# A change to a kernel

A Trainium2 kernel in raw Bass. Each change is traced through the code before it is run; then its result is given, and at the end why.

## The inputs

From the reference program:

~~~python
kernel_name = 'mk_vit_tower_postln_d1_tok_img768_r4_138674'
~~~

The reference program's inputs, by name, type and shape:

~~~text
x: float32 [8, 3, 512, 192]
L0_tok_freq_bands: float32 [6]
L0_tok_W: float32 [192, 6912]
L0_attn_w_qkv: float32 [576, 192]
L0_attn_b_qkv: float32 [576]
L0_attn_w_proj: float32 [192, 192]
L0_attn_b_proj: float32 [192]
L0_ffn_gate_w: float32 [8, 192]
L0_ffn_w13: float32 [8, 1024, 192]
L0_ffn_w2: float32 [8, 192, 512]
L0_ffn_norm_w: float32 [8, 192]
~~~

## The kernel

This version passes the check below. Parts that the changes do not touch are left out, as marked.

~~~python
from contextlib import ExitStack
import concourse.bass as bass
from concourse import mybir
F32 = mybir.dt.float32
F32R = mybir.dt.float32r
U32 = mybir.dt.uint32
ALU = mybir.AluOpType
ACT = mybir.ActivationFunctionType
AX = mybir.AxisListType
P = 128
BATCHES = 8
SEQ = 512
TILES = SEQ // P
TOKENS = BATCHES * SEQ
D = 192
HALF = D // 2
VALUES = 3 * D
BANDS = 6
XCHUNKS = 5
ANGLES = 4 * BANDS + BANDS // 2
KTILES = 2 * ANGLES
HEADS, HD = 12, 16
GROUPS = 6
# ... lines 24 to 28 left out
NOWHERE = 1 << 20
ROUND = 12582912.0
TWO_PI = 6.283185
# ... lines 32 to 45 stand in the diff
    n = ANGLES - A_FIRST
# ... lines 47 to 60 stand in the diff
    buf = nc.dram_tensor("slot_rows", (SLOTS, ROW), F32).ap()
    ybuf = nc.dram_tensor("pick_out", (TOKENS * TOPK, D), F32).ap()
    h1d = nc.dram_tensor("h1_rows", (BATCHES, P, TILES * D), F32).ap()
    with ExitStack() as keep:
        sb = lambda name, shape: keep.enter_context(nc.sbuf_tensor(name, shape, F32))
# ... lines 66 to 73 left out
def tok_attention(nc, x, fband, wtok, wqkv, wproj, gate, consts, spread, buf, ybuf, h1d, cst, gap_all, kept_all):
    with ExitStack() as ctx:
        sb = lambda name, shape, dt=F32: ctx.enter_context(nc.sbuf_tensor(name, shape, dt))
        ps = lambda name, shape: ctx.enter_context(nc.psum_tensor(name, shape, F32))
        sem = lambda name: ctx.enter_context(nc.semaphore(name))
        wk = sb("wk", [P, KTILES, D])
        fb = sb("fb", [P, 9])
        xt = sb("xt", [P, XCHUNKS, SEQ])
        turn = sb("turn", [P, RING_T, SEQ])
        frac = sb("frac", [P, RING_T, SEQ])
        feat = sb("feat", [P, RING_F, SEQ])
        h = sb("h", [P, TILES, D])
        hres = sb("hres", [P, TILES, D])
        hTh = sb("hTh", [P, 2, SEQ], F32R)
        hTl = sb("hTl", [HALF, 2, SEQ], F32R)
        h1T = sb("h1T", [HALF, 2, SEQ])
        wqh = sb("wqh", [HALF + 1, 2, 3 * D], F32R)
        wql = sb("wql", [HALF + 1, 2, 3 * D], F32R)
        spr = sb("spr", [HALF, 2, 3, 2, HALF], F32R)
        high = sb("high", [HALF, 2, 2, SEQ], F32R)
        low = sb("low", [HALF, 2, 2, SEQ], F32R)
# ... lines 95 to 101 stand in the diff
        wp = sb("wp", [P, QUADS, D])
        r = sb("r", [P, TILES, D])
        stats = sb("stats", [P, TILES, 6])
        mv = sb("mv", [P, TILES, 2])
        rstd = sb("rstd", [P, TILES])
        h1 = sb("h1", [P, TILES, D])
# ... lines 108 to 117 left out
        both = sb("both", [P, TILES, E])
# ... lines 119 to 122 left out
        base = sb("base", [P, TILES * TOPK])
        far = sb("far", [P, TILES * TOPK])
        sidx_f = sb("sidx_f", [P, TILES * TOPK])
# ... lines 126 to 133 stand in the diff
        x_in = [sem(f"x_in{c}") for c in range(XCHUNKS)]
        fills = sem("fills")
        filled = sem("filled")
        preset = sem("preset")
# ... lines 138 to 140 left out
        h_in, hres_in = sem("h_in"), sem("hres_in")
        full = sem("full")
        left = [sem(f"left{j}") for j in range(2)]
        parts_in = sem("parts_in")
# ... lines 145 to 151 stand in the diff
        h1_in, h1_saved, z_free = sem("h1_in"), sem("h1_saved"), sem("z_free")
        ss_in, rz_in = sem("ss_in"), sem("rz_in")
        picks_in, z_in = sem("picks_in"), sem("z_in")
# ... lines 155 to 160 left out
        ident = cst[:, C_ID:C_ID + P]
        wq_raw = z[0:HALF + 1, :, :, :].rearrange("p t k d -> p (t k d)")[:, 0:6 * D].rearrange("p (h n) -> p h n", h=2)
        spread_raw = [b[0:HALF, :, :].rearrange("p t d -> p (t d)")[:, 0:6 * HALF] for b in (r, h1)]
        block = ctx.enter_context(nc.Block())
        def following(make, bt, nxt):
            def ahead(a):
                if bt is not None and a + RING_T < ANGLES:
                    make(bt, a + RING_T)
                elif nxt is not None:
                    make(nxt, a + RING_T - ANGLES)
            return ahead
        def heads(u, s):
            return kx[0:HALF, 4 * u:4 * u + 4, :].rearrange("p (g s) n -> p g s n", s=2)[:, :, s, :]
        raw = tokacc[0:HALF, :, :].rearrange("p (g t) n -> p g (t n)", g=2)
        def filled_up(eng, i, u):
            p, n = place(i, u)
            eng.wait_ge(full, 2 * n + p + 1)
            return pair[p]
        def has_left(eng, i, u):
            p, n = place(i, u)
            eng.wait_ge(left[p], n + 2)
        @block.sync
        def _(sp):
# ... lines 184 to 198 left out
            for j in range(SLOTS // P // 20):
                sp.dma_start(rows[:, j * n:(j + 1) * n],
                             pr[:, :, :, :].rearrange("p a b s -> p (a b s)")[:, 0:n]).then_inc(filled, 16)
            rows = ybuf.rearrange("(p s) d -> p (s d)", p=P)
            n = QUADS * SEQ
            for j in range(8):
                sp.dma_start(rows[:, j * n:(j + 1) * n],
                             osb[:, :, :].rearrange("p q s -> p (q s)")).then_inc(filled, 16)
            def load_x(bt):
                for c in range(XCHUNKS):
                    last = min(6 * (c + 1), ANGLES)
                    sp.wait_ge(turn_in, (bt - 1) * ANGLES + last)
                    sp.wait_ge(frac_in, (bt - 1) * ANGLES + last)
                    sp.dma_start(xt[:, c, :], x[bass.ds(bt, 1), :, c, :].rearrange("a p s -> (a p) s")).then_inc(x_in[c], 16)
            def save_h1(j):
                sp.wait_ge(h1_in, j + 1)
                sp.dma_start(h1d[bass.ds(j, 1)].rearrange("a p n -> (a p) n"),
                             h1[:, :, :].rearrange("p t d -> p (t d)")).then_inc(h1_saved, 16)
# ... lines 217 to 224 left out
        def _(dve):
            def band(a):
                return (a // BANDS, a % BANDS) if a < 4 * BANDS else (4, BANDS + a - 4 * BANDS)
            def turns(bt, a):
# ... lines 229 to 233 left out
                nc.vector.tensor_scalar(turn[:, a % RING_T, :], xt[:, c, :], fb[:, f:f + 1], ROUND,
                                        ALU.mult, ALU.add).then_inc(turn_in, 1)
            def angle(bt, a):
# ... lines 237 to 239 left out
                dve.wait_ge(turn_in, bt * ANGLES + a + 1)
                dve.wait_ge(frac_in, bt * ANGLES + a + 1)
                nc.vector.scalar_tensor_tensor(out=frac[:, s, :], in0=turn[:, s, :], scalar=ROUND,
                                               in1=frac[:, s, :], op0=ALU.subtract,
                                               op1=ALU.subtract).then_inc(sine_arg, 1)
                if a + 1 < ANGLES:
                    turns(bt, a + 1)
# ... lines 247 to 256 stand in the diff
                    nc.vector.tensor_copy(high[:, 1, :, :], raw).then_inc(khigh_in, 1)
                dve.wait_ge(khigh_in if w else qhigh_in, bt + 1)
                nc.vector.tensor_tensor(low[:, w, :, :], raw, high[:, w, :, :].bitcast(F32),
                                        ALU.subtract).then_inc(low_in, 1)
            def normalise(i, q):
                dve.wait_ge(osb_in, i * QUADS + q + 1)
                dve.sem_inc(alone, 1)
                nc.vector.stream_shuffle(den[:, :], osb[:, q, :], [16 + m % 16 for m in range(32)]).then_inc(norm_step, 1)
                dve.wait_ge(norm_step, i * NORM_STEPS + 2 * q + 1)
                nc.vector.reciprocal(den[:, :], den[:, :]).then_inc(norm_step, 1)
                dve.wait_ge(norm_step, i * NORM_STEPS + 2 * q + 2)
                nc.vector.tensor_tensor(osb[:, q, :], osb[:, q, :], den[:, :], ALU.mult).then_inc(onorm_in, 1)
                dve.wait_ge(onorm_in, i * QUADS + q + 1)
            def tail(j, i, u0, ahead):
# ... lines 271 to 276 left out
                p = filled_up(dve, i, u0)
                dve.wait_ge(hres_in, j + 1)
                nc.vector.tensor_tensor(r[:, :, :], p[:, :, :].rearrange("p b (t n) -> p (b t) n", n=256)[:, :, 0:D],
                                        hres[:, :, :], ALU.add).then_inc(left[place(i, u0)[0]], 1)
                has_left(dve, i, u0)
# ... lines 282 to 292 left out
                for t in range(TILES):
                    last = nc.vector.tensor_scalar(h1[:, t, :], r[:, t, :], mv[:, t, 0:1], rstd[:, t:t + 1],
                                                   ALU.subtract, ALU.mult)
                last.then_inc(h1_in, 1)
                p = filled_up(dve, i, u0 + 1)
                nc.vector.tensor_copy(h1T[:, :, :], p[0:HALF, :, :]).then_inc(left[place(i, u0 + 1)[0]], 1)
# ... lines 299 to 302 left out
                for t in range(TILES):
                    nc.vector.tensor_scalar(z[:, t, :, 0:D], h1[:, t, :].unsqueeze(1).to_broadcast([P, TOPK, D]),
                                            rz[:, t:t + 1], 2.0, ALU.mult, ALU.mult)
# ... lines 306 to 308 left out
                step(nc.vector.tensor_scalar(dst[:, :], dst[:, :], float(SEQ * TOPK), None, ALU.add))
                p = filled_up(dve, i, u0 + 2)
                nc.vector.tensor_copy(lg[:, :, :], p[:, 0, 0:TILES * E].rearrange("p (t e) -> p t e", e=E)
                                      ).then_inc(left[place(i, u0 + 2)[0]], 1)
                has_left(dve, i, u0 + 2)
# ... lines 314 to 322 left out
                step(nc.vector.tensor_tensor(gap_all[:, bass.ds(j * TILES, TILES)],
                                             mx8[:, :, 1], mx8[:, :, 0], ALU.subtract))
                after_step()
                step(nc.vector.tensor_tensor(
                    oh[:, :, :], cst[:, C_IOTA:C_IOTA + E].unsqueeze(1).to_broadcast([P, TILES * TOPK, E]),
                    idx[:, :].unsqueeze(2).to_broadcast([P, TILES * TOPK, E]), ALU.is_equal))
# ... lines 329 to 338 left out
                p = filled_up(dve, i, u0 + 3)
                nc.vector.tensor_copy(posx[:, :, :], p[:, 0, 0:TILES * E].rearrange("p (t e) -> p t e", e=E)
                                      ).then_inc(left[place(i, u0 + 3)[0]], 1)
                has_left(dve, i, u0 + 3)
                step(nc.vector.tensor_copy(run[:, 0, :], run[:, TILES, :]))
                step(nc.vector.tensor_tensor(
                    sel[:, :, :].rearrange("p (t k) e -> p t k e", k=TOPK), ohk,
                    posx[:, :, :].unsqueeze(2).to_broadcast([P, TILES, TOPK, E]), ALU.mult))
                step(nc.vector.tensor_scalar(base[:, :], idx[:, :], float(CAP), None, ALU.mult))
                after_step()
                step(nc.vector.tensor_reduce(pos[:, :], sel[:, :, :], AX.X, ALU.add))
                after_step()
                step(nc.vector.tensor_scalar(far[:, :], pos[:, :], float(CAP), float(SLOTS), ALU.is_ge, ALU.mult))
# ... lines 352 to 361 left out
            def attention(i, bt, nxt, has_tail=True):
                ahead = following(angle, bt, nxt)
                for u in range(QS, P_UNITS):
                    if u < KS and (u - QS) % 2:
                        p = filled_up(dve, i, u)
                        nc.vector.tensor_copy(qx[0:HALF, 2 * (u - QS):2 * (u - QS) + 2, :], p[0:HALF, :, :]
                                              ).then_inc(left[place(i, u)[0]], 1)
                    if u >= KS:
                        p = filled_up(dve, i, u)
                        dve.wait_ge(kx_in, i * 3 + u - KS + 1)
                        nc.vector.tensor_scalar(heads(u - KS, 1), p[0:HALF, :, :], cst[0:HALF, C_MASK + 1:C_MASK + 2],
                                                None, ALU.mult).then_inc(left[place(i, u)[0]], 1)
                    if u == QS + 1 and has_tail:
                        normalise(i - 1, QUADS - 1)
                    for a in P_ANGLES.get(u, []):
                        ahead(a)
                if has_tail:
                    tail(i - 1, i, P_UNITS, ahead)
                else:
# ... lines 381 to 404 stand in the diff
            dve.wait_ge(fills, 2)
            nc.vector.memset(pr[:, :, :, :].rearrange("p a b s -> p (a b s)")[:, 0:20 * ROW]
                             .rearrange("p (s d) -> p s d", d=ROW)[:, :, D].bitcast(U32), NOWHERE).then_inc(fills, 1)
            dve.sem_inc(left[0], 1)
            dve.sem_inc(left[1], 1)
            dve.sem_inc(h1_saved, 16)
            dve.wait_ge(fband_in, 16)
            for a in range(ANGLES):
                angle(0, a)
# ... lines 414 to 420 stand in the diff
                        nc.vector.tensor_copy(hTh[HALF:P, 0, :], cst[HALF:P, C_ONE:C_ONE + 1].to_broadcast([P - HALF, SEQ]))
                        nc.vector.tensor_copy(dst[:, :], cst[:, C_DST:C_DST + TILES * TOPK])
                    hd = a - 8
                    nc.vector.tensor_copy(kx[HALF:P, hd, :],
                                          cst[HALF:P, C_ID + HALF + hd:C_ID + HALF + hd + 1].to_broadcast([P - HALF, SEQ])
                                          ).then_inc(preset, 1)
            dve.wait_ge(parts_in, 1)
            nc.vector.tensor_tensor(wql[:, :, :], wq_raw, wqh[:, :, :].bitcast(F32), ALU.subtract).then_inc(preset, 1)
# ... lines 429 to 436 stand in the diff
            with dve.Fori(1, BATCHES - 2) as i:
                attention(i, i + 1, i + 2)
# ... lines 439 to 445 stand in the diff
                c, f = (a // BANDS, a % BANDS) if a < 4 * BANDS else (4, BANDS + a - 4 * BANDS)
                if a % BANDS == 0:
# ... lines 448 to 450 left out
                nc.scalar.activation(frac[:, a % RING_T, :], xt[:, c, :], ACT.Copy,
                                     scale=fb[:, f:f + 1]).then_inc(frac_in, 1)
            def features(bt, a, more=True):
                s = a % RING_T
                act.wait_ge(sine_arg, bt * ANGLES + a + 1)
                act.wait_ge(feat_free, bt * KTILES + 2 * a + 1)
                nc.scalar.activation(feat[:, 2 * a % RING_F, :], frac[:, s, :], ACT.Sin,
                                     scale=-TWO_PI).then_inc(feat_in, 1)
                act.wait_ge(cosine_arg, bt * ANGLES + a + 1)
                act.wait_ge(feat_free, bt * KTILES + 2 * a + 2)
                nc.scalar.activation(feat[:, (2 * a + 1) % RING_F, :], turn[:, s, :], ACT.Sin,
                                     bias=cst[:, C_HPI:C_HPI + 1], scale=-TWO_PI).then_inc(feat_in, 1)
                if a + RING_T < ANGLES:
                    product(bt, a + RING_T)
                elif more:
                    product(bt + 1, a + RING_T - ANGLES)
            def embedding_leaves(bt):
                act.wait_ge(feat_free, bt * KTILES + KTILES + RING_F)
                if not isinstance(bt, int):
                    act.wait_ge(hres_in, bt)
                elif bt > 0:
                    act.wait_ge(hres_in, bt)
                nc.scalar.activation(h[:, :, :], tokacc[:, :, 0:D], ACT.Copy).then_inc(h_in, 1)
            def tail(j, ahead):
                for a in T_ANGLES[0]:
                    ahead(a)
                act.wait_ge(h1_in, j + 1)
                act.wait_ge(z_free, j + 1)
                for t in range(TILES):
                    last = nc.scalar.activation(z[:, t, 0, 0:D], h1[:, t, :], ACT.Square, accum_out=ss[:, t:t + 1])
                last.then_inc(ss_in, 1)
# ... lines 482 to 500 stand in the diff
                        nc.scalar.activation(qx[0:HALF, 2 * (u - QS):2 * (u - QS) + 2, :], p[0:HALF, :, :], ACT.Copy
                                             ).then_inc(left[place(i, u)[0]], 1)
                    if u >= KS:
                        p = filled_up(act, i, u)
                        nc.scalar.activation(heads(u - KS, 0), p[0:HALF, :, :], ACT.Copy,
                                             scale=cst[0:HALF, C_MASK:C_MASK + 1]).then_inc(kx_in, 1)
                    for a in P_ANGLES.get(u, []):
                        ahead(a)
                if has_tail:
                    tail(i - 1, ahead)
# ... lines 511 to 530 stand in the diff
                        u = ub + 2 * n + j
                        p = filled_up(act, i, u)
                        nc.scalar.activation(pr[:, n % 2, 2 * j:2 * j + 2, :], p[:, :, :], ACT.Exp,
                                             scale=HD ** -0.5).then_inc(left[place(i, u)[0]], 1)
# ... lines 535 to 543 left out
            for a in range(ANGLES):
                features(0, a)
                if a == 12:
                    act.wait_ge(loaded, 16 * 5)
                    nc.scalar.activation(wqh[:, :, :], wq_raw, ACT.Copy).then_inc(parts_in, 1)
                    for w in range(2):
# ... lines 550 to 557 stand in the diff
            act.wait_ge(filled, 16 * 12)
            act.wait_ge(preset, PRESETS)
# ... lines 560 to 564 left out
            tail(BATCHES - 1, following(features, None, None))
        @block.tensor
        def _(pe):
            def embed(bt, a):
# ... lines 569 to 575 stand in the diff
                        last = nc.tensor.matmul(tokacc[:, t, 0:D], feat[:, kt % RING_F, t * P:(t + 1) * P],
                                                wk[:, kt, :], start=(kt == 0 and t % 2 == 0),
                                                stop=(kt == KTILES - 1), skip_group_check=True)
                    last.then_inc(feat_free, 1)
            def pair_free(i, u):
# ... lines 581 to 592 stand in the diff
                p = pair_free(i, u0)
                for t in range(TILES):
                    for q in range(QUADS):
                        last = nc.tensor.matmul(p[:, t // 2, (t % 2) * 256:(t % 2) * 256 + D],
                                                osb[:, q, t * P:(t + 1) * P], wp[:, q, :],
                                                start=(q == 0), stop=(q == QUADS - 1))
                last.then_inc(full, 1)
# ... lines 600 to 606 stand in the diff
                p = pair_free(i, u0 + 2)
                for t in range(TILES):
                    for k in range(2):
                        last = nc.tensor.matmul(p[:, 0, t * E:(t + 1) * E], h1T[:, k, t * P:(t + 1) * P], gw[:, k, :],
                                                start=(k == 0), stop=(k == 1))
                last.then_inc(full, 1)
                for a in T_ANGLES[2]:
                    angle(a)
                pe.wait_ge(picks_in, j + 1)
                p = pair_free(i, u0 + 3)
                nc.tensor.matmul(p[:, 0, 0:TILES * E], cst[:, C_UP:C_UP + P],
                                 both[:, :, :].rearrange("p t e -> p (t e)"), start=True, stop=False)
                nc.tensor.matmul(p[:, 0, 0:TILES * E], cst[:, C_ONE:C_ONE + P],
                                 run[:, 0:TILES, :].rearrange("p t e -> p (t e)"), start=False, stop=True).then_inc(full, 1)
                for a in T_ANGLES[3]:
                    angle(a)
            terms = [(w, hh, k) for w, hh in ((wqh, hTh), (wql, hTh), (wqh, hTl)) for k in range(2)]
            rows_of = lambda hh, k: slice(0, HALF + 1 if k == 0 and hh is hTh else HALF)
            def products(bt, w, steps):
                for n in steps:
# ... lines 627 to 629 left out
                    if n == 0 and w:
                        pe.wait_ge(low_in, 2 * bt + w)
                    cols = slice(w * D + g * HALF, w * D + (g + 1) * HALF)
                    ins = nc.tensor.matmul(raw[:, g, :], ww[rows, k, cols], hh[rows, k, :],
# ... lines 634 to 649 stand in the diff
                    for s in range(2):
                        g = 2 * (u - first) + s
                        nc.tensor.matmul(p[0:HALF, s, :], spr[:, w, g % 3, 0, :], high[:, w, g // 3, :],
# ... lines 653 to 655 left out
                    last.then_inc(full, 1)
                    for a in P_ANGLES.get(u, []):
                        angle(a)
                if has_tail:
                    tail(i - 1, i, P_UNITS, bt)
                else:
                    for a in [a for gap in T_ANGLES for a in gap]:
                        angle(a)
# ... lines 664 to 674 stand in the diff
                    last.then_inc(full, 1)
# ... lines 676 to 689 stand in the diff
                    has_left(pe, i, ub + 2 * n + 1)
# ... lines 691 to 703 stand in the diff
                            hd = 4 * (n // TILES) + 2 * s + m
                            last = nc.tensor.matmul(p[:, m, :], kx[:, hd, t * P:(t + 1) * P], qx[:, hd // 2, :],
                                                    start=True, stop=True)
# ... lines 707 to 712 stand in the diff
            pe.sem_inc(feat_free, RING_F)
            pe.sem_inc(pr_free, 2)
            for a in range(ANGLES):
                embed(0, a)
            pe.wait_ge(loaded, 16 * 5)
            pe.wait_ge(parts_in, 3)
# ... lines 719 to 733 stand in the diff
            def keep_h(i):
                pool.wait_ge(h_in, i + 1)
                pool.sem_inc(alone, 1)
                nc.gpsimd.tensor_copy(hres[:, :, :], h[:, :, :]).then_inc(hres_in, 1)
            def tail(j):
                pool.wait_ge(var_in, j + 1)
                pool.sem_inc(alone, 1)
                nc.gpsimd.tensor_scalar(rstd[:, :], mv[:, :, 1], 1e-5, None, ALU.add).then_inc(pool_step, 1)
                pool.wait_ge(pool_step, j * POOL_STEPS + 1)
                nc.gpsimd.tensor_tensor(rstd[:, :], rstd[:, :], nhalf, ALU.pow).then_inc(rstd_in, 1)
                pool.wait_ge(ss_in, j + 1)
                pool.sem_inc(alone, 1)
                nc.gpsimd.tensor_scalar(rz[:, :], ss[:, :], 4.0 / D, 1e-6, ALU.mult, ALU.add).then_inc(pool_step, 1)
                pool.wait_ge(pool_step, j * POOL_STEPS + 2)
                nc.gpsimd.tensor_tensor(rz[:, :], rz[:, :], nhalf, ALU.pow).then_inc(rz_in, 1)
# ... lines 749 to 764 left out
            with pool.Fori(1, BATCHES) as i:
                tail(i - 1)
                keep_h(i)
                scatter(i - 1)
            tail(BATCHES - 1)
            scatter(BATCHES - 1)
def experts(nc, nw, w13, w2, buf, ybuf, h1d, cst, h1_all, cw, gap_all, kept_all):
# ... lines 772 to 775 left out
    with ExitStack() as ctx:
        sb = lambda name, shape, dt=F32: ctx.enter_context(nc.sbuf_tensor(name, shape, dt))
        ps = lambda name, shape: ctx.enter_context(nc.psum_tensor(name, shape, F32))
        sem = lambda name: ctx.enter_context(nc.semaphore(name))
# ... lines 780 to 799 left out
        psT = [ps(f"psT{s}", [P, 2, GS]) for s in range(2)]
        psG = [ps(f"psG{c}", [P, 2, GS]) for c in range(CH)]
        psY = [ps(f"psY{s}", [P, 2, 256]) for s in range(2)]
# ... lines 803 to 815 left out
        ident = cst[:, C_ID:C_ID + P]
        block = ctx.enter_context(nc.Block())
        def following(ep, m, more):
            return (ep, m + 1) if m + 1 < PG else (ep + 1, 0) if more else None
        @block.sync
        def _(sp):
# ... lines 822 to 832 left out
            def pair(ep, first=False):
# ... lines 834 to 842 left out
            pair(0, first=True)
            with sp.Fori(1, E // 2) as ep:
                weights(ep, 0)
                pair(ep)
        @block.tensor
        def _(pe):
            def turn(ep, m):
                pe.wait_ge(z_got[m % NG], (ep * 2 + m // NG + 1) * 16)
                pe.wait_ge(zl_in, ep * PG + m + 1)
                for k in range(2):
                    for s in range(2):
                        last = nc.tensor.transpose(psT[m % 2][0:HALF, k, s * P:(s + 1) * P],
                                                   zin[m % NG][:, s, k * HALF:(k + 1) * HALF], ident)
# ... lines 856 to 880 left out
            def pair(ep, more, first=False):
                for m in range(PG):
                    nxt = following(ep, m, more)
# ... lines 884 to 891 left out
            pair(0, True, first=True)
            with pe.Fori(1, E // 2 - 1) as ep:
                pair(ep, True)
            pair(E // 2 - 1, False)
            output(E // 2 - 1, PG - 1)
        def pieces(p, scale):
            return [(w13r[p][:, k, :], w13h[p][:, k, :], w13l[p][:, k, :], scale[:, k, :]) for k in range(2)] + \
# ... lines 899 to 901 left out
        def _(act):
            def split(ep, p, x):
                raw, hi, _, scale = pieces(p, (nwp, nwq)[p])[x]
# ... lines 905 to 909 left out
                nc.scalar.activation(hi, raw, ACT.Copy, scale=scale).then_inc(wh_in, 1)
            def group(ep, m):
# ... lines 912 to 914 left out
                nc.scalar.activation(zh[m % 2][:, :, :], psT[m % 2][0:HALF, :, :], ACT.Copy).then_inc(zh_in, 1)
            def high(ep, m, c):
# ... lines 917 to 919 left out
                nc.scalar.activation(ah[m % 2][:, c, :], av[:, c, :], ACT.Copy).then_inc(ah_in, 1)
            def leave(ep, m):
# ... lines 922 to 924 left out
                nc.scalar.activation(ysb[m % 2][:, :, :], psY[m % 2][:, :, 0:D], ACT.Copy).then_inc(y_in, 1)
            def pair(ep, more, first=False):
                for m in range(PG):
                    nxt = following(ep, m, more)
# ... lines 929 to 942 left out
                    if m in SPLITS and (more or not SPLITS[m][0]):
# ... lines 944 to 950 left out
            pair(0, True, first=True)
            with act.Fori(1, E // 2 - 1) as ep:
                pair(ep, True)
            pair(E // 2 - 1, False)
            leave(E // 2 - 1, PG - 1)
        @block.vector
        def _(dve):
# ... lines 958 to 963 left out
            def split(ep, p, x):
                if x == 0:
                    scale_of(ep, p)
                raw, hi, lo, scale = pieces(p, (nwp, nwq)[p])[x]
                dve.wait_ge(wh_in, (2 * ep + p) * 3 + x + 1)
                nc.vector.scalar_tensor_tensor(out=lo, in0=raw, scalar=scale, in1=hi.bitcast(F32), op0=ALU.mult,
                                               op1=ALU.subtract).then_inc(wl_in, 1)
            def group(ep, m):
                dve.wait_ge(zh_in, ep * PG + m + 1)
                nc.vector.tensor_tensor(zl[m % 2][:, :, :], psT[m % 2][0:HALF, :, :], zh[m % 2][:, :, :].bitcast(F32),
                                        ALU.subtract).then_inc(zl_in, 1)
            def low(ep, m, c):
                dve.wait_ge(ah_in, (ep * PG + m) * CH + c + 1)
                nc.vector.tensor_tensor(al[m % 2][:, c, :], av[:, c, :], ah[m % 2][:, c, :].bitcast(F32),
                                        ALU.subtract).then_inc(al_in, 1)
            def pair(ep, more):
                for m in range(PG):
                    nxt = following(ep, m, more)
                    if nxt:
                        group(*nxt)
                    for c in range(CH):
# ... lines 985 to 988 left out
                        nc.vector.tensor_tensor(av[:, c, :], sg[:, c, :], psG[c][:, 1, :], ALU.mult).then_inc(av_in, 1)
# ... lines 990 to 994 left out
                    if m in SPLITS and (more or not SPLITS[m][0]):
# ... lines 996 to 1000 left out
            done = [0]
            def step(ins):
                done[0] += 1
                ins.then_inc(weight_step, 1)
                dve.wait_ge(weight_step, done[0])
# ... lines 1006 to 1009 left out
            step(nc.vector.tensor_tensor(cw[:, :, 0], total[:, :], kept[:, :, 0], ALU.mult))
            step(nc.vector.tensor_tensor(cw[:, :, 1], total[:, :], second[:, :], ALU.mult))
            step(nc.vector.tensor_tensor(cw[:, :, 1], cw[:, :, 1], kept[:, :, 1], ALU.mult))
# ... lines 1013 to 1018 left out
            pair(0, True)
            with dve.Fori(1, E // 2 - 1) as ep:
                pair(ep, True)
            pair(E // 2 - 1, False)
        @block.gpsimd
        def _(pool):
# ... lines 1025 to 1036 left out
            for t in range(NT):
                nc.gpsimd.tensor_scalar(h1_all[:, t, :], h1_all[:, t, :], keepw[:, t:t + 1], 1.0, ALU.mult, ALU.mult)
# ... lines 1039 to 1043 left out
def combine(nc, ybuf, out, cst, h1_all, cw):
    with ExitStack() as ctx:
        sb = lambda name, shape, dt=F32: ctx.enter_context(nc.sbuf_tensor(name, shape, dt))
        sem = lambda name: ctx.enter_context(nc.semaphore(name))
# ... lines 1048 to 1070 left out
        def _(dve):
            def normal(b):
                dve.wait_ge(rstd_in, b + 1)
                nc.vector.scalar_tensor_tensor(out=shift[:, b, :], in0=mv[:, b, :, 0], scalar=-1.0,
                                               in1=rstd[:, b, :], op0=ALU.mult, op1=ALU.mult).then_inc(shift_in, 1)
            for b in range(BATCHES):
# ... lines 1077 to 1081 left out
                for k in range(TOPK):
                    for t in range(TILES):
                        if k:
                            dve.wait_ge(sum_step, b * PER + n[0] - TILES + 1)
                        step(nc.vector.scalar_tensor_tensor(
                            out=r[:, b, t, :], in0=f[:, b, t, k, :], scalar=cw[:, b * TILES + t, k:k + 1],
                            in1=r[:, b, t, :] if k else h1_all[:, b * TILES + t, :], op0=ALU.mult, op1=ALU.add))
# ... lines 1089 to 1109 left out
        def _(act):
            for b in range(BATCHES):
                act.wait_ge(shift_in, b + 1)
                for t in range(TILES):
                    last = nc.scalar.activation(res[:, b, t, :], r[:, b, t, :], ACT.Identity,
                                                scale=rstd[:, b, t:t + 1], bias=shift[:, b, t:t + 1])
                last.then_inc(res_in, 1)
def _layout(x, L0_tok_freq_bands, L0_tok_W, L0_attn_w_qkv, L0_attn_b_qkv, L0_attn_w_proj, L0_attn_b_proj,
# ... lines 1118 to 1120 left out
    xv = np.asarray(x).reshape(BATCHES, SEQ, VALUES).transpose(0, 2, 1)
    xv = np.concatenate([xv, xv[:, 4 * P:]], axis=1).reshape(BATCHES, XCHUNKS, P, SEQ)
# ... lines 1123 to 1131 left out
    for n in range(ANGLES):
# ... lines 1133 to 1173 left out
def kernel(**inputs):
# ... lines 1175 to 1182 left out
    out = nc.dram_tensor("out_0_dram", (BATCHES, SEQ, D), _mybir.dt.float32, kind="ExternalOutput").ap()
# ... lines 1184 to 1186 left out
~~~

## The check

Each version is built for the chip and then run in the instruction-level simulator with its race detector on. The run must end, and the outputs must be finite and agree with the reference within bounds. A version can fail by a data race, a semaphore race, a deadlock, NaN or inf, wrong values, a read of memory that it has not written, or a refusal by the build. The simulator fills memory that was never written with NaN and refuses most reads of bytes that still belong to an earlier tile.

## Change 1, to the kernel above

~~~diff
--- before.py
+++ after.py
@@ -32,14 +32,16 @@
 HALF_PI = 1.5707963
 RING_F, RING_T = 6, 3
 WPIECES = 9
-P_UNITS, TAIL_UNITS, A_UNITS, B_UNITS = 7, 4, 24, 24
-QS, KS = 1, 4
-A_TURN = 19
-Q_STEPS = {u: range(4 * (u - 21), 4 * (u - 20)) for u in range(21, 24)}
-K_STEPS = {n: range(3 * (n - 3), 3 * (n - 2)) for n in range(3, 7)}
-UNITS = P_UNITS + TAIL_UNITS + A_UNITS + 1 + B_UNITS
+P_UNITS, TAIL_UNITS, A_UNITS, B_UNITS = 6, 4, 24, 24
+QS, KS = 0, 3
+UNITS = P_UNITS + TAIL_UNITS + A_UNITS + B_UNITS
 NPV = QUADS * TILES
-P_ANGLES = {1: [0], 3: [1], 5: [2], 6: [3, 4]}
+EARLY = 8
+ROWS_AT, A_TURN = 18, 19
+Q_STEPS = {u: range(4 * (u - 20), 4 * (u - 19)) for u in range(20, 23)}
+K_STEPS = {0: range(0, 4), 1: range(4, 8), 2: range(8, 10), 3: range(10, 12)}
+LATE_ROWS_AT = 1
+P_ANGLES = {0: [0], 2: [1], 4: [2], 5: [3, 4]}
 T_ANGLES = [[5, 6, 7], [8], [9], []]
 A_FIRST, A_SPREAD = 10, 17
 def a_angles(u):
@@ -47,14 +49,12 @@
     return [] if u >= A_SPREAD else [A_FIRST + k for k in range(u * n // A_SPREAD, (u + 1) * n // A_SPREAD)]
 def place(i, u):
     if isinstance(i, int) and i == 0:
-        return (1 + u) % 2, (1 + u) // 2
-    return (u + 1) % 2, UNITS // 2 * i + (1 - TAIL_UNITS + u) // 2
+        return u % 2, u // 2
+    return u % 2, UNITS // 2 * i + (u - TAIL_UNITS) // 2
 def first_a(i):
     return P_UNITS + (0 if isinstance(i, int) and i == 0 else TAIL_UNITS)
-def a_unit(i, u, more):
-    return first_a(i) + u + (1 if more and u >= A_TURN else 0)
-def first_b(i, more):
-    return first_a(i) + A_UNITS + (1 if more else 0)
+def first_b(i):
+    return first_a(i) + A_UNITS
 C_ID, C_UP, C_ONE, C_IOTA, C_MASK, C_HPI, C_NHALF, C_DST = 0, 128, 256, 384, 392, 394, 395, 399
 C_ALL = 407
 def build(nc, x, fband, wtok, wqkv, wproj, gate, nw, w13, w2, consts, spread, out):
@@ -95,7 +95,7 @@
         qx = sb("qx", [P, GROUPS, SEQ], F32R)
         kx = sb("kx", [P, HEADS, SEQ], F32R)
         v = sb("v", [P, TILES, HEADS, 32])
-        mx = sb("mx", [P, TILES, 32])
+        mx = [sb(f"mx{x}", [P, TILES, 32]) for x in range(2)]
         pr = sb("pr", [P, 2, 4, SEQ])
         osb = sb("osb", [P, QUADS, SEQ])
         den = sb("den", [P, SEQ])
@@ -126,8 +126,9 @@
         sidx = sb("sidx", [P, TILES * TOPK], U32)
         tokacc = ps("tokacc", [P, TILES, 256])
         pair = [ps(f"pair{j}", [P, 2, 512]) for j in range(2)]
-        psO = ps("psO", [P, 512])
-        psM = ps("psM", [P, 512])
+        side = ps("side", [P, 2, 512])
+        psO = side[:, 0, :]
+        psM = side[:, 1, :]
         loaded = sem("loaded")
         fband_in, const_in = sem("fband_in"), sem("const_in")
         wk_in = [sem(f"wk_in{j}") for j in range(WPIECES)]
@@ -145,7 +146,9 @@
         raw_full, low_in = sem("raw_full"), sem("low_in")
         qhigh_in, khigh_in = sem("qhigh_in"), sem("khigh_in")
         kx_in, hTh_in = sem("kx_in"), sem("hTh_in")
-        mrow_full, mrow_in, mrest_in = sem("mrow_full"), sem("mrow_in"), sem("mrest_in")
+        mrow_full, mrow_in = sem("mrow_full"), sem("mrow_in")
+        mdup_in, mlate_full, mlate_in = sem("mdup_in"), sem("mlate_full"), sem("mlate_in")
+        hT_full, hTl_in, v_full, v_in = sem("hT_full"), sem("hTl_in"), sem("v_full"), sem("v_in")
         pr_free = sem("pr_free")
         osb_in, onorm_in = sem("osb_in"), sem("onorm_in")
         var_in, rstd_in = sem("var_in"), sem("rstd_in")
@@ -247,10 +250,10 @@
                 dve.wait_ge(sine_arg, bt * ANGLES + a + 1)
                 nc.vector.tensor_scalar(turn[:, s, :].bitcast(U32), frac[:, s, :].bitcast(U32), 0x7FFFFFFF, None,
                                         ALU.bitwise_and).then_inc(cosine_arg, 1)
-            def transposed(bt, p, pl):
+            def transposed(bt):
                 dve.wait_ge(hTh_in, bt + 1)
-                nc.vector.tensor_tensor(hTl[:, :, :], p[0:HALF, :, :], hTh[0:HALF, :, :].bitcast(F32),
-                                        ALU.subtract).then_inc(left[pl], 1)
+                nc.vector.tensor_tensor(hTl[:, :, :], side[0:HALF, :, :], hTh[0:HALF, :, :].bitcast(F32),
+                                        ALU.subtract).then_inc(hTl_in, 1)
             def split(bt, w):
                 if w:
                     dve.wait_ge(raw_full, 2 * bt + 2)
@@ -381,24 +384,27 @@
                     for a in [a for gap in T_ANGLES for a in gap]:
                         ahead(a)
                 for u in range(A_UNITS):
-                    if u == A_TURN and bt is not None:
-                        w = first_a(i) + A_TURN
-                        transposed(bt, filled_up(dve, i, w), place(i, w)[0])
                     hd, t = u // 2, 2 * (u % 2)
-                    w = a_unit(i, u, bt is not None)
-                    p = filled_up(dve, i, w)
-                    nc.vector.tensor_reduce(mx[:, t:t + 2, hd], p[:, :, :], AX.X, ALU.max
-                                            ).then_inc(left[place(i, w)[0]], 1)
+                    p = filled_up(dve, i, first_a(i) + u)
+                    nc.vector.tensor_reduce(mx[hd >= EARLY][:, t:t + 2, hd], p[:, :, :], AX.X, ALU.max
+                                            ).then_inc(left[place(i, first_a(i) + u)[0]], 1)
                     for a in a_angles(u):
                         ahead(a)
+                    if u == A_TURN and bt is not None:
+                        transposed(bt)
+                    if u == A_TURN + 1:
+                        dve.wait_ge(mrow_in, i + 1)
+                        nc.vector.tensor_copy(qx[HALF:P, 2:4, :], qx[HALF:P, 0, :].bitcast(F32).unsqueeze(1)
+                                              .to_broadcast([P - HALF, 2, SEQ])).then_inc(mdup_in, 1)
                 if bt is not None:
                     split(bt, 0)
-                dve.wait_ge(mrow_in, i + 1)
-                nc.vector.tensor_copy(qx[HALF:P, 2:GROUPS, :], qx[HALF:P, 0, :].bitcast(F32).unsqueeze(1)
-                                      .to_broadcast([P - HALF, GROUPS - 2, SEQ])).then_inc(mrest_in, 1)
-                normalise(i, 0)
+                dve.wait_ge(mlate_full, i + 1)
+                nc.vector.tensor_scalar(qx[HALF:P, 4:GROUPS, :],
+                                        psM[HALF:P, :].unsqueeze(1).to_broadcast([P - HALF, GROUPS - 4, SEQ]),
+                                        -1.0, None, ALU.mult).then_inc(mlate_in, 1)
                 if bt is not None:
                     split(bt, 1)
+                normalise(i, 0)
                 normalise(i, 1)
             nc.vector.memset(pr[:, :, :, :], 0.0).then_inc(fills, 1)
             nc.vector.memset(osb[:, :, :], 0.0).then_inc(fills, 1)
@@ -414,7 +420,8 @@
                 if a == 6:
                     nc.vector.memset(v[:, :, :, :], 1.0)
                     nc.vector.memset(run[:, 0, :], 0.0)
-                    nc.vector.memset(mx[:, :, :], 0.0).then_inc(preset, 1)
+                    nc.vector.memset(mx[0][:, :, :], 0.0)
+                    nc.vector.memset(mx[1][:, :, :], 0.0).then_inc(preset, 1)
                 if a >= 8 and a < 8 + HEADS:
                     if a == 8:
                         dve.wait_ge(const_in, 16)
@@ -429,8 +436,7 @@
             dve.wait_ge(preset, PRESETS)
             for a in range(RING_T):
                 angle(1, a)
-            dve.wait_ge(full, 1)
-            transposed(0, pair[0], 0)
+            transposed(0)
             split(0, 0)
             split(0, 1)
             attention(0, 1, 2, has_tail=False)
@@ -439,7 +445,7 @@
             attention(BATCHES - 2, BATCHES - 1, None)
             attention(BATCHES - 1, None, None)
             normalise(BATCHES - 1, QUADS - 1)
-            tail(BATCHES - 1, BATCHES - 1, UNITS - 1, following(angle, None, None))
+            tail(BATCHES - 1, BATCHES - 1, UNITS, following(angle, None, None))
         @block.scalar
         def _(act):
             def product(bt, a):
@@ -482,19 +488,20 @@
                 for gap in T_ANGLES[1:]:
                     for a in gap:
                         ahead(a)
-            def turned(bt, p):
-                nc.scalar.activation(hTh[0:HALF, :, :], p[0:HALF, :, :], ACT.Copy).then_inc(hTh_in, 1)
+            def turned(bt):
+                act.wait_ge(hT_full, bt + 1)
+                nc.scalar.activation(hTh[0:HALF, :, :], side[0:HALF, :, :], ACT.Copy).then_inc(hTh_in, 1)
             def q_high(bt):
                 act.wait_ge(raw_full, 2 * bt + 1)
                 nc.scalar.activation(high[:, 0, :, :], raw, ACT.Copy).then_inc(qhigh_in, 1)
             def attention(i, bt, nxt, has_tail=True):
                 ahead = following(lambda n, a: features(n, a, nxt is not None), bt, nxt)
-                p = filled_up(act, i, 0)
+                act.wait_ge(v_full, i + 1)
                 for x in range(2):
                     last = nc.scalar.activation(v[:, 2 * x:2 * x + 2, :, 0:HD],
-                                                p[:, x, :].rearrange("p (t n) -> p t n", n=256)[:, :, 0:D]
+                                                tokacc[:, 2 * x:2 * x + 2, 0:D]
                                                 .rearrange("p t (h d) -> p t h d", d=HD), ACT.Copy)
-                last.then_inc(left[place(i, 0)[0]], 1)
+                last.then_inc(v_in, 1)
                 for u in range(QS, P_UNITS):
                     if u < KS and (u - QS) % 2 == 0:
                         p = filled_up(act, i, u)
@@ -511,20 +518,23 @@
                 else:
                     for a in [a for gap in T_ANGLES for a in gap]:
                         ahead(a)
+                def early_rows():
+                    act.wait_ge(mrow_full, i + 1)
+                    nc.scalar.activation(qx[HALF:P, 0:2, :], psM[HALF:P, :].unsqueeze(1).to_broadcast([P - HALF, 2, SEQ]),
+                                         ACT.Copy, scale=-1.0).then_inc(mrow_in, 1)
                 for u in range(A_UNITS):
                     for a in a_angles(u):
+                        if a == ANGLES - 1 and bt is not None:
+                            embedding_leaves(bt)
                         ahead(a)
+                early_rows()
                 if bt is not None:
-                    embedding_leaves(bt)
-                    turned(bt, filled_up(act, i, first_a(i) + A_TURN))
+                    turned(bt)
                     q_high(bt)
-                act.wait_ge(mrow_full, i + 1)
-                nc.scalar.activation(qx[HALF:P, 0:2, :], psM[HALF:P, :].unsqueeze(1).to_broadcast([P - HALF, 2, SEQ]),
-                                     ACT.Copy, scale=-1.0).then_inc(mrow_in, 1)
                 def leave(q):
                     act.wait_ge(pr_free, i * NPV + TILES * (q + 1) + 2)
-                    nc.scalar.activation(osb[:, q, :], psO[:, :], ACT.Copy).then_inc(osb_in, 1)
-                ub = first_b(i, bt is not None)
+                    nc.scalar.activation(osb[:, q, :], psO, ACT.Copy).then_inc(osb_in, 1)
+                ub = first_b(i)
                 for n in range(NPV):
                     act.wait_ge(pr_free, i * NPV + n + 1)
                     for j in range(2):
@@ -550,8 +560,7 @@
                         nc.scalar.activation(spr[:, w, :, :, :].rearrange("p j h n -> p (j h n)"), spread_raw[w],
                                              ACT.Copy).then_inc(parts_in, 1)
             embedding_leaves(0)
-            act.wait_ge(full, 1)
-            turned(0, pair[0])
+            turned(0)
             for a in range(RING_T):
                 features(1, a)
             q_high(0)
@@ -569,7 +578,7 @@
                 for kt in (2 * a, 2 * a + 1):
                     pe.wait_ge(feat_in, bt * KTILES + kt + 1)
                     if kt == 0 and not (isinstance(bt, int) and bt == 0):
-                        pe.wait_ge(h_in, bt)
+                        pe.wait_ge(v_in, bt)
                     if isinstance(bt, int) and bt == 0 and kt % (KTILES // WPIECES) == 0:
                         pe.wait_ge(wk_in[kt // (KTILES // WPIECES)], 16)
                     for t in range(TILES):
@@ -581,12 +590,12 @@
                 p, n = place(i, u)
                 pe.wait_ge(left[p], n + 1)
                 return pair[p]
-            def transposes(src, p):
+            def transposes(src, p, done):
                 for k in range(2):
                     for t in range(TILES):
                         last = nc.tensor.transpose(p[0:HALF, k, t * P:(t + 1) * P],
                                                    src[:, t, k * HALF:(k + 1) * HALF], ident)
-                last.then_inc(full, 1)
+                last.then_inc(done, 1)
             def tail(j, i, u0, bt):
                 angle = lambda a: bt is not None and embed(bt, a)
                 pe.wait_ge(onorm_in, j * QUADS + QUADS)
@@ -600,7 +609,7 @@
                 for a in T_ANGLES[0]:
                     angle(a)
                 pe.wait_ge(h1_in, j + 1)
-                transposes(h1, pair_free(i, u0 + 1))
+                transposes(h1, pair_free(i, u0 + 1), full)
                 for a in T_ANGLES[1]:
                     angle(a)
                 has_left(pe, i, u0 + 1)
@@ -634,16 +643,19 @@
                                            start=(x == 0), stop=(x == 5))
                     if n == 11:
                         ins.then_inc(raw_full, 1)
+            def maxima_rows(x, done):
+                for t in range(TILES):
+                    last = nc.tensor.matmul(side[HALF:P, 1, t * P:(t + 1) * P], mx[x][:, t, :], ident, start=True, stop=True)
+                last.then_inc(done, 1)
             def attention(i, bt, has_tail=True):
                 angle = lambda a: bt is not None and embed(bt, a)
-                p = pair_free(i, 0)
+                pe.wait_ge(low_in, 2 * i + 2)
                 for t in range(TILES):
                     for n, (ww, hh, k) in enumerate(terms):
-                        last = nc.tensor.matmul(p[:, t // 2, (t % 2) * 256:(t % 2) * 256 + D],
+                        last = nc.tensor.matmul(tokacc[:, t, 0:D],
                                                 hh[rows_of(hh, k), k, t * P:(t + 1) * P],
                                                 ww[rows_of(hh, k), k, 2 * D:3 * D], start=(n == 0), stop=(n == 5))
-                last.then_inc(full, 1)
-                pe.wait_ge(low_in, 2 * i + 2)
+                last.then_inc(v_full, 1)
                 for u in range(QS, P_UNITS):
                     w, first = (0, QS) if u < KS else (1, KS)
                     p = pair_free(i, u)
@@ -664,11 +676,15 @@
                 has_left(pe, i, P_UNITS - 2)
                 has_left(pe, i, P_UNITS - 1)
                 for u in range(A_UNITS):
+                    if u == ROWS_AT:
+                        has_left(pe, i, first_a(i) + 2 * EARLY - 2)
+                        has_left(pe, i, first_a(i) + 2 * EARLY - 1)
+                        maxima_rows(0, mrow_full)
                     if u == A_TURN and bt is not None:
                         pe.wait_ge(h_in, bt + 1)
-                        transposes(h, pair_free(i, first_a(i) + u))
+                        transposes(h, side, hT_full)
                     hd, t = u // 2, 2 * (u % 2)
-                    p = pair_free(i, a_unit(i, u, bt is not None))
+                    p = pair_free(i, first_a(i) + u)
                     for s in range(2):
                         last = nc.tensor.matmul(p[:, s, :], qx[0:HALF, hd // 2, (t + s) * P:(t + s + 1) * P],
                                                 kx[0:HALF, hd, :], start=True, stop=True)
@@ -676,14 +692,10 @@
                     for a in a_angles(u):
                         angle(a)
                     if u in Q_STEPS and bt is not None:
-                        has_left(pe, i, first_a(i) + A_TURN)
+                        pe.wait_ge(hTl_in, bt + 1)
                         products(bt, 0, Q_STEPS[u])
-                has_left(pe, i, a_unit(i, A_UNITS - 1, bt is not None))
-                for t in range(TILES):
-                    last = nc.tensor.matmul(psM[HALF:P, t * P:(t + 1) * P], mx[:, t, :], ident, start=True, stop=True)
-                last.then_inc(mrow_full, 1)
                 pe.wait_ge(mrow_in, i + 1)
-                ub = first_b(i, bt is not None)
+                ub = first_b(i)
                 def weigh(n):
                     q, t = n // TILES, n % TILES
                     has_left(pe, i, ub + 2 * n)
@@ -691,13 +703,15 @@
                     if t == 0 and not (isinstance(i, int) and i * QUADS + q == 0):
                         pe.wait_ge(osb_in, i * QUADS + q)
                     for j in range(4):
-                        last = nc.tensor.matmul(psO[32 * j:32 * j + 32, :], v[:, t, 4 * q + j, :], pr[:, n % 2, j, :],
+                        last = nc.tensor.matmul(side[32 * j:32 * j + 32, 0, :], v[:, t, 4 * q + j, :], pr[:, n % 2, j, :],
                                                 start=(t == 0), stop=(t == TILES - 1))
                     last.then_inc(pr_free, 1)
                 for n in range(NPV):
                     t = n % TILES
                     if n == TILES:
-                        pe.wait_ge(mrest_in, i + 1)
+                        pe.wait_ge(mdup_in, i + 1)
+                    if n == 2 * TILES:
+                        pe.wait_ge(mlate_in, i + 1)
                     for s in range(2):
                         p = pair_free(i, ub + 2 * n + s)
                         for m in range(2):
@@ -707,6 +721,11 @@
                         last.then_inc(full, 1)
                     if n in K_STEPS and bt is not None:
                         products(bt, 1, K_STEPS[n])
+                    if n == LATE_ROWS_AT:
+                        pe.wait_ge(mrow_in, i + 1)
+                        has_left(pe, i, ub - 2)
+                        has_left(pe, i, ub - 1)
+                        maxima_rows(1, mlate_full)
                     if n:
                         weigh(n - 1)
                 weigh(NPV - 1)
@@ -719,15 +738,15 @@
             pe.wait_ge(const_in, 16)
             pe.wait_ge(preset, PRESETS)
             pe.wait_ge(h_in, 1)
-            transposes(h, pair[0])
-            pe.wait_ge(left[0], 2)
+            transposes(h, side, hT_full)
+            pe.wait_ge(hTl_in, 1)
             products(0, 0, range(12))
             products(0, 1, range(12))
             attention(0, 1, has_tail=False)
             with pe.Fori(1, BATCHES - 1) as i:
                 attention(i, i + 1)
             attention(BATCHES - 1, None)
-            tail(BATCHES - 1, BATCHES - 1, UNITS - 1, None)
+            tail(BATCHES - 1, BATCHES - 1, UNITS, None)
         @block.gpsimd
         def _(pool):
             nhalf = cst[:, C_NHALF:C_NHALF + TILES]
~~~

### Trace

1. Hunks, in diff order.
 - Constants: P_UNITS 7→6, QS/KS 0/3, UNITS 58, EARLY, ROWS_AT, LATE_ROWS_AT, Q_STEPS, K_STEPS and P_ANGLES. `place` and `first_b` are rewritten and `a_unit` is dropped.
 - SBUF: `mx` becomes two tensors. PSUM: `psO` and `psM` become the two halves of `side`.
 - Semaphores: mrest_in goes. mdup_in, mlate_full, mlate_in, hT_full, hTl_in, v_full and v_in arrive.
 - DVE: `transposed` reads `side`, reduces go to mx[0] or mx[1], the duplicate copy covers groups 2:4, a late PSUM read fills groups 4:6, and normalise(i,0) moves after split 1. There are two memsets and a new prologue.
 - ACT: `turned` reads `side`, v is read from tokacc, embedding_leaves moves before angle 26's `ahead`, and early_rows is added.
 - PE: embed waits on v_in, v goes into tokacc, transposes go into `side`, maxima_rows runs twice, and weigh uses side[:,0].

2. Unit numbering. Batch 0 has 6+24+24=54 units, so each pair uses n=0..26. For i=1, u=0, `29*1 + (0-4)//2` = 27, and u=1 gives 29+(-3)//2 = 27 on pair 1. This is continuous. Batch 1 ends at u=57 with n=29+26=55; batch 2 starts at 58-2=56. The last tail uses u0=58 after first_b 34+24=58, which fits. The prologue transposes no longer increment `full`, and unit 0 waits for full≥1, so the counts agree. `left` starts at 1, and each unit has one increment: ACT on Q units 0 and 2, DVE on 1, DVE on K units 3–5, DVE on the tail units, DVE on A units, ACT on B units. The wait `i * 3 + u - KS + 1` gives 1,2,3.

3. PSUM space: tokacc takes 2 banks, the pairs 4 and `side` 2, which is 8. SBUF grows by 4*32*4=512 bytes per partition. The printed large tensors (wk 41472, kx 24576, pr 16384, qx and feat 12288 each, and the rest) sum to roughly 200 KiB. The shape of z and many small tensors are left out, so the total cannot be formed; this stays a residual doubt.

4. Is tokacc free when v is written into it? Its last users are `raw` and the embedding. PE runs `pe.wait_ge(low_in, 2 * i + 2)` first. That is split(i,1)'s subtraction; it follows DVE's high copy, and split 0 already waited for ACT's qhigh_in. Every read of raw is therefore over. V groups start per t; t=1's start clears bits over t=0's finished group but leaves its data, as the Trainium skill's PSUM page says (bits, not data). The next embed has `pe.wait_ge(v_in, bt)`; attention i makes v_in i+1=bt, so ACT's read precedes the overwrite.

5. Does that embed wait stall P unit 0? PE issues v, then unit 0, then embed(bt,0). ACT first waits v_full and copies v, then reads unit 0, then runs features(bt,3), which needs embed(bt,0). The chain is linear. The old v is read by weigh of i-1, issued earlier on PE; matmuls complete in program order, so v_full covers those reads.

6. embedding_leaves at angle 26. a_angles places one angle per u=0..16, so angle 26 falls at u=16. It waits for the feature matmuls of all 54 k-tiles. PE reaches embed(bt,26) after unit 16, which needs DVE reduces 14 and 15. DVE's angles nxt 0 and 1 there need products issued in features(bt,24) and (bt,25), at ahead(21) and (22). No cycle. hres_in≥bt is keep_h(i), after pool's tail(i-1), which this attention's tail feeds. With nxt None, the loop still reaches a=26 and calls it.

7. A-phase order. PE u=18 waits for units 14 and 15, exactly heads up to 7, and reads mx[0] while DVE writes heads 8+ to mx[1]; the tensors differ. PE u=19 waits h_in (ACT u=16), writes `side`, then issues unit 19. ACT runs early_rows (mrow_full, u=18), then turned (hT_full). DVE reduces 19, then waits hTh_in. PE u=20 issues its unit, which needs reduce 18, then waits hTl_in, already on its way. DVE reduces 20 and waits mrow_in. Steps 0–4, 4–8 and 8–12 end at u=22, so raw_full rises and q_high proceeds. With bt None these turn waits vanish on all three engines.

8. Does `side` collide? While ACT reads psM[96:128], PE may write transposes to side[0:96,1]. Same bank, but quadrants 0–2 against 3. The Trainium skill's PSUM page states that different quadrants of one bank may be accessed at once and measured them clean, and that first_mm clears only written quadrants. DVE's `transposed` starts after hTh_in, set by ACT's later instruction. Bank 0's last psO read in batch i-1 is covered by the PE tail's `pe.wait_ge(onorm_in, j * QUADS + QUADS)`. Bank 0's first weigh follows PE's hTl_in wait.

9. Late rows. At n=1 PE waits mrow_in, so the early read of psM is over, and has_left(ub-2), (ub-1) covers heads 8–11. The matmul overwrites quadrant 3. DVE, after split(bt,0), waits mlate_full. Could PE need DVE before that? K products n=0 need low_in 2bt+1, which split(bt,0) gives first. Exp and `left` in B are ACT's. At n=8 PE waits mlate_in, so DVE can deliver. The next batch's early maxima therefore come after that read.

10. Values. mx[0] holds heads 0–7 and zeros elsewhere; mx[1] holds heads 8–11 and zeros. kx row 96+hd selects row hd. Groups 0–1 come from early_rows, 2–3 from DVE's copy, 4–5 from the late rows. B heads: n 0–3 uses 0–3 (mrow_in), n 4–7 uses 4–7 (mdup_in), n 8–11 uses 8–11 (mlate_in). Each is waited for. The memset of mx[0] precedes the counted memset on DVE, and the preset count is unchanged. qx rows 96+ are rewritten only after mrow_full or mlate_full, later on PE than the previous batch's scores.

11. Operands. The DVE late read has one PSUM input, starting at partition 96 for 32 partitions, broadcast over two groups into SBUF. The activation reading tokacc covers two whole banks, as `h` already does. Tensor-engine outputs remain within one bank each.

12. K steps and tail end. 4+4+2+2 ends at n=3, so split(bt,1) gets raw_full 2bt+2 without DVE having to finish anything in B. normalise(i,0) then waits for ACT's osb, whose pr_free comes from weigh(3). Nothing in PE's B loop waits for normalise. The lines holding the `leave` calls are left out, but their body changed only in naming psO.

13. Prologue. PE transposes into `side`, ACT turned(0) follows hT_full≥1, DVE transposed(0) gives hTl_in 1, then products run. ACT's features(1,0..2) need DVE angles that precede transposed(0). q_high follows. No cycle.

14. Weighing: no fault follows from the printed lines. The riskiest new access is v into tokacc, over raw and before the next embedding; low_in 2i+2 and v_in=bt close it. Next is the shared bank of psM and the transposes, closed by disjoint quadrants. What remains is the unseen SBUF total. The forecast is a pass.

Verdict before the run: it passes the check (chance of passing: 86 in 100).

### Result

The version passed the check.

## Why change 1 passed

A near version failed with a data race:

~~~text
PsumBankConflict: PSUM bank conflict (core 0): DVE READ(pair1) and the earlier PE WRITE(pair1) both use PSUM bank 4, partitions 0-31, and nothing orders them: the earlier instruction is PE instruction #3798 and engine DVE is only synchronized with PE instructions through #3794.
Prior Instruction I-5718 :  PE Matmult out=[dt.float32@pair1_set+256:[[1024, 128], [1, 192]]] in=[dt.float32@wp_set:[[576, 128], [1, 192]], dt.float32@osb_set+128:[[1536, 128], [1, 128]]] start_tensor_calc=True stop_tensor_calc=False tile_size=(128, 128) tile_position=(0, 0) 
[cut]
~~~

From that version to this one:

~~~diff
--- before.py
+++ after.py
@@ -446,5 +446,5 @@
             attention(BATCHES - 1, None, None)
             normalise(BATCHES - 1, QUADS - 1)
-            tail(BATCHES - 1, BATCHES - 1, UNITS - 1, following(angle, None, None))
+            tail(BATCHES - 1, BATCHES - 1, UNITS, following(angle, None, None))
         @block.scalar
         def _(act):
@@ -747,5 +747,5 @@
                 attention(i, i + 1)
             attention(BATCHES - 1, None)
-            tail(BATCHES - 1, BATCHES - 1, UNITS - 1, None)
+            tail(BATCHES - 1, BATCHES - 1, UNITS, None)
         @block.gpsimd
         def _(pool):
~~~

Likeliest break: the unit numbers of the last, separate tail. `place` turns a unit into a pair and a count that PE and DVE must share, and UNITS no longer counts an optional transposing unit. It is now 6+4+24+24 = 58. Batch 7 runs units 0 to 57, so the tail must begin at 58: pair 0, n = 203+27 = 230. `eng.wait_ge(full, 2 * n + p + 1)` then asks for 461, a value that only the tail's own projection group reaches.

The near version passed `UNITS - 1` = 57, the last score unit's number: pair 1, n = 229. PE wrote the projection into pair1 and DVE waited for full ≥ 460, which unit 57 had already supplied. So nothing ordered DVE's read, likely the `hres` addition, behind the projection. The message fits: the PE write takes wp and `osb_set+128` at `pair1_set+256`, the t=1, q=0 matmul. DVE was synchronized only through #3794, likely the last matmul of `weigh(NPV - 1)`, four before #3798.

In the old kernel `UNITS - 1` was right: UNITS was 60, and the last batch, without the transposing unit, ended at 58. The deciding rule comes from the code, a wait must need an increment that covers the write it guards. The message supplies the bank conflict. The PSUM page agrees that a PE write and a DVE read in one bank and quadrant collide. Chip behaviour: not run.

The trace in hindsight. The forecast was right. Step 2 decided it: "the last tail uses u0=58 after first_b 34+24=58, which fits".

Step 6 is false in "which needs DVE reduces 14 and 15": `pair_free` for unit 16 waits on the same pair's previous unit, so reduce 14 alone; its no-cycle finding stands. Step 11 is false in "covers two whole banks": each of the two calls reads t slots `2 * x:2 * x + 2`, 192 of every 256 columns, inside one bank.

Step 3 left the SBUF total open because shapes are left out; the build settles that doubt. Step 12 rested partly on the left-out `leave` calls. The disjoint-quadrant sharing of `side` passed the checker; on a chip it is not run.

To carry over. When a change removes or moves a unit in a numbered ring of buffers, recompute the first number of every separately called epilogue. Check that its wait count exceeds what the previous unit already supplied.
